# A change to a kernel

A Trainium2 kernel in Tile for eight cores. Each change is traced through the code before it is run; then its result is given, and at the end why.

## The inputs

From the reference program:

~~~python
kernel_name = 'mk_perceiver_d1_seqx_r2_49ff15'
~~~

The reference program's inputs, by name, type and shape, before any split over the cores:

~~~text
x: bfloat16 [1, 512, 512]
ctx_768: bfloat16 [1, 8192, 384]
L0_xattn_Wq: bfloat16 [512, 1024]
L0_xattn_Wk: bfloat16 [384, 1024]
L0_xattn_Wv: bfloat16 [384, 1024]
L0_xattn_Wo: bfloat16 [1024, 512]
L0_xattn_bo: bfloat16 [512]
L0_attn_Wq: bfloat16 [512, 512]
L0_attn_Wk: bfloat16 [512, 512]
L0_attn_Wv: bfloat16 [512, 512]
L0_attn_Wo: bfloat16 [512, 512]
L0_ffn_router_w: bfloat16 [512, 8]
L0_ffn_w_in: bfloat16 [8, 512, 512]
L0_ffn_b_in: bfloat16 [8, 512]
L0_ffn_w_out: bfloat16 [8, 512, 512]
L0_ffn_b_out: bfloat16 [8, 512]
~~~

## The kernel

This version passes the check below. Lines that stand in the diff are not repeated here, as marked.

~~~python
import math
import ml_dtypes
import numpy as np
import concourse.bass as bass
import concourse.tile as tile
from concourse import mybir
BF = mybir.dt.bfloat16
F32 = mybir.dt.float32
ACT = mybir.ActivationFunctionType
ALU = mybir.AluOpType
GROUPS = [list(range(8))]
NC = 8
EPS = 1e-5
BIG = 3.0e38
def input_shard_spec():
    ax = ("core_a", "core_b", "hbm")
    return {
        "x": (None, ax, None),
        "ctx_768": (None, ax, None),
        "L0_attn_Wq": (ax, None),
        "L0_attn_Wk": (ax, None),
        "L0_attn_Wv": (ax, None),
        "L0_attn_Wo": (ax, None),
    }
def _tables():
    bf = ml_dtypes.bfloat16
    cst = np.zeros((128, 272), np.float32)
    cst[:, 0:128] = np.eye(128)
    for r in range(8):
        for xx in range(16):
            cst[16 * r + xx, 128 + xx] = 1.0
    cst[:, 144:272] = 1.0
    inv = (1.0 / 10000.0 ** (np.arange(0, 32, 2, dtype=np.float32) / np.float32(32))).astype(np.float32)
    pos = np.arange(512, dtype=np.float32)
    fr = np.outer(pos, inv).astype(np.float32)
    cos, sin = np.cos(fr), np.sin(fr)
    rope = np.zeros((8, 128, 4, 64), np.float32)
    sc = -1.0 / math.sqrt(32.0)
    for d in range(128):
        j = d % 32
        f = j % 16
        sg = -1.0 if j < 16 else 1.0
        for r in range(8):
            p = slice(64 * r, 64 * r + 64)
            rope[r, d, 0] = cos[p, f]
            rope[r, d, 1] = sg * sin[p, f]
            rope[r, d, 2] = cos[p, f] * sc
            rope[r, d, 3] = sg * sin[p, f] * sc
    mask = np.zeros((8, 128, 4, 8, 16), np.float32)
    t, r, xx = np.meshgrid(np.arange(4), np.arange(8), np.arange(16), indexing="ij")
    tok = 64 * r + 16 * t + xx
    for c in range(8):
        for i in range(128):
            mask[c, i] = np.where(tok > 64 * c + i % 64, BIG, 0.0)
    return cst.astype(bf), rope.reshape(8, 128, 256), mask.reshape(8, 128, 512).astype(bf)
class Kernel:
    def __init__(self, tc, ins, outs):
        self.tc, self.nc, self.ins, self.outs = tc, tc.nc, ins, outs
    def load(self):
        nc, sp, ins = self.nc, self.sp, self.ins
        cst, rope, mask = _tables()
        cst_d = nc.inline_tensor(cst, name="cst_tab")
        rope_d = nc.inline_tensor(rope, name="rope_tab")
# ... lines 64 to 69 stand in the diff
        A.dma_start(out=self.cst[:], in_=cst_d[:, :])
        self.ctx = [sp.tile([128, 4, 384], BF, tag="cx", name=f"ctx{i}", bufs=2) for i in range(2)]
        cv = ins["ctx_768"][0].rearrange("(k p) c -> p k c", p=128)
        wqv = ins["L0_xattn_Wq"][:, :].rearrange("(c p) n -> p c n", p=128)
        wkv = ins["L0_xattn_Wk"][:, :].rearrange("(c p) n -> p c n", p=128)
        wvv = ins["L0_xattn_Wv"][:, :].rearrange("(c p) n -> p c n", p=128)
        self.wq = sp.tile([128, 4, 1024], BF, tag="wq", name="wq")
        self.wk = [sp.tile([128, 3, n], BF, name=f"wk{n}") for n in (256, 768)]
        self.wv = [sp.tile([128, 3, n], BF, name=f"wv{n}") for n in (256, 768)]
        A.dma_start(out=self.wq[:, :, 0:512], in_=wqv[:, :, 0:512])
        S.dma_start(out=self.ctx[0][:], in_=cv[:, 0:4, :])
# ... lines 81 to 92 stand in the diff
        S.dma_start(out=self.rope[:].rearrange("p a b -> p (a b)"), in_=rope_d[bass.ds(pid, 1), :, :].rearrange("o p f -> (o p) f"))
        self.mask = sp.tile([128, 512], BF, name="mask")
        S.dma_start(out=self.mask[:], in_=mask_d[bass.ds(pid, 1), :, :].rearrange("o p f -> (o p) f"))
        self.wrb = sp.tile([128, 4, 8], BF, name="wrb")
        S.dma_start(out=self.wrb[:], in_=ins["L0_ffn_router_w"][:, :].rearrange("(c p) n -> p c n", p=128))
        self.bin = sp.tile([128, 512], BF, name="bin")
        nc.gpsimd.memset(self.bin[:], 0.0)
        S.dma_start(out=self.bin[0:8, :], in_=ins["L0_ffn_b_in"][:, :])
        self.bout = sp.tile([128, 512], BF, name="bout")
        nc.gpsimd.memset(self.bout[:], 0.0)
        S.dma_start(out=self.bout[0:8, :], in_=ins["L0_ffn_b_out"][:, :])
        self.wo = sp.tile([128, 8, 512], BF, name="wo")
        self.win = [sp.tile([128, 4, 512], BF, name=f"win{e}") for e in range(8)]
        self.wout = [sp.tile([128, 4, 512], BF, name=f"wout{e}") for e in range(6)]
        wov = ins["L0_xattn_Wo"][:, :].rearrange("(c p) n -> p c n", p=128)
        self.bulk = [(self.wo[:, 0:4, :], wov[:, 0:4, :]), (self.wo[:, 4:8, :], wov[:, 4:8, :])]
        self.bulk += [(self.win[e][:], ins["L0_ffn_w_in"][e].rearrange("(c p) n -> p c n", p=128)) for e in range(8)]
        self.bulk += [(self.wout[e][:], ins["L0_ffn_w_out"][e].rearrange("(c p) n -> p c n", p=128)) for e in range(6)]
        self.ident = self.cst[:, 0:128]
        self.sel = self.cst[:, 128:144]
        self.mhalf = sp.tile([128, 1], F32, name="mhalf")
        nc.gpsimd.memset(self.mhalf[:], -0.5)
        self.id32 = sp.tile([64, 64], F32, name="id32")
        nc.gpsimd.tensor_copy(self.id32[:], self.cst[0:64, 0:64])
        self.wr = sp.tile([128, 4, 8], F32, name="wr")
        nc.gpsimd.tensor_copy(self.wr[:], self.wrb[:])
    def late_weights(self):
        w = self.sp.tile([128, 2, 4, 512], BF, tag="wq", name="wout67")
        for e in (6, 7):
            self.wout.append(w[:, e - 6])
            self.bulk.append((w[:, e - 6], self.ins["L0_ffn_w_out"][e].rearrange("(c p) n -> p c n", p=128)))
    def load_bulk(self, behind):
        if not self.bulk:
            return
        dst, src = self.bulk.pop(0)
        d = self.nc.sync.dma_start(out=dst, in_=src)
        self.after(d, behind)
    def after(self, late, early):
        self.tc.add_manual_dep(late.ins, early.ins.name, mybir.DependencyInfo(mybir.DependencyClass.Sync, mybir.DependencyReason.DATA), reason="paced load")
    def wcol(self, w, c, j):
        return w[0][:, c, 128 * j : 128 * j + 128] if j < 2 else w[1][:, c, 128 * j - 256 : 128 * j - 128]
# ... lines 134 to 158 stand in the diff
        xt = sp.tile([128, 4, 64], BF, name=f"xt{tag}")
        nc.vector.tensor_copy(xt[:].rearrange("p c t -> p (c t)"), ps[:, 0:256])
        if not fp32:
            return xt
        x32 = sp.tile([128, 4, 64], F32, name=f"x32{tag}")
        nc.scalar.copy(x32[:].rearrange("p c t -> p (c t)"), ps[:, 0:256])
# ... lines 165 to 203 stand in the diff
        ps = self.kvbank(BF)
        for g in range(2):
            for c in range(4):
                o = (4 * g + c) * 128
                nc.tensor.transpose(ps[:, o : o + 128], self.aw[:, g, 128 * c : 128 * c + 128], self.ident)
        nc.vector.tensor_copy(wt[:, 0].rearrange("p c o -> p (c o)"), ps[:, 0:512])
        nc.vector.tensor_copy(wt[:, 1].rearrange("p c o -> p (c o)"), ps[:, 512:1024])
        dv = self.wt[:].rearrange("p g c w (r o) -> p g (c w) r o", r=8)
        sv = wt[:].rearrange("p g c (w o) -> p g (c w) o", w=2)
# ... lines 213 to 224 stand in the diff
        for c in range(3):
            nc.tensor.matmul(ps[:], lhsT=self.wcol(self.wk, c, j), rhs=self.ctxT[i][:, c, :], start=c == 0, stop=c == 2)
        self.KT[j, i] = self.sp.tile([128, 512], BF, tag=f"KT{i}", name=f"KT{i}", bufs=2)
        nc.vector.tensor_copy(self.KT[j, i][:], ps[:])
    def proj_v(self, j, i, ps=None):
        nc = self.nc
        ps = self.kvbank() if ps is None else ps
        for k in range(4):
            for c in range(3):
                nc.tensor.matmul(ps[:, 128 * k : 128 * k + 128], lhsT=self.ctxT[i][:, c, 128 * k : 128 * k + 128], rhs=self.wcol(self.wv, c, j), start=c == 0, stop=c == 2)
        self.V[j, i] = self.sp.tile([128, 4, 2, 65], BF, tag=f"V{i}", name=f"V{i}", bufs=2)
        nc.gpsimd.memset(self.V[j, i][:, :, :, 64:65], 1.0)
        nc.vector.tensor_copy(self.V[j, i][:, :, :, 0:64], ps[:].rearrange("p (k a d) -> p k a d", k=4, a=2))
    def alloc_kv(self):
        sp = self.sp
        self.KT, self.V = {}, {}
        self.recv = [sp.tile([128, 4, 256], BF, name=f"recv{j}") for j in range(8)]
        self.wt = sp.tile([128, 2, 4, 2, 512], BF, tag="wt", name="wtall")
        self.wrot = sp.tile([128, 4, 2, 512], BF, name="wrot")
        self.OT = [sp.tile([128, 64], BF, name=f"OT{j}") for j in range(8)]
    def qk(self, u):
        nc = self.nc
        j, hq, kp = u // 8, (u // 4) % 2, u % 4
        s = self.sbank()
        for i in range(2):
            k = 2 * kp + i
            for a in range(2):
                p = slice(64 * a, 64 * a + 64)
                q = self.qall[j // 4][p, :, 64 * (j % 4) + 32 * hq : 64 * (j % 4) + 32 * hq + 32].rearrange("p r (t x) -> p t r x", t=2)
                nc.tensor.matmul(s[:, a, 256 * i : 256 * i + 256], lhsT=self.KT[j, k // 4][p, 128 * (k % 4) : 128 * (k % 4) + 128], rhs=q, start=True, stop=True)
        P = self.sp.tile([128, 2, 512], BF, tag="P", name="P", bufs=4)
        self.exps[u] = nc.scalar.activation(out=P[:], in_=s[:], func=ACT.Exp, scale=0.125)
        self.P[u] = P
    def pv(self, u, cc):
        nc = self.nc
        j, hq, kp = u // 8, (u // 4) % 2, u % 4
        if kp == 0:
            self.O = self.obank()
        P, O = self.P.pop(u), self.O
        for i in range(2):
            k = 2 * kp + i
            for a in range(2):
                for t in range(2):
                    o = 65 * (2 * t + a)
                    nc.tensor.matmul(O[:, o : o + 65], lhsT=P[:, a, 256 * i + 128 * t : 256 * i + 128 * t + 128], rhs=self.V[j, k // 4][:, k % 4, a, :], start=(k == 0 and a == 0 and t == 0), stop=(k == 7), skip_group_check=True)
        if kp == 3:
            if hq == 0:
                self.osb = self.sp.tile([128, 4, 4, 64], BF, tag="osb", name="osb", bufs=2)
            osb = self.osb
            ov = O[:, 0:260].rearrange("p (t a f) -> p t a f", t=2, a=2)
            nc.vector.tensor_copy(osb[:, 2 * hq : 2 * hq + 2, 0:2, :], ov[:, :, :, 0:64])
            nc.vector.tensor_copy(osb[:, 2 * hq : 2 * hq + 2, 2:4, :], ov[:, :, :, 64:65].to_broadcast([128, 2, 2, 64]))
            if hq == 1:
                inc = cc.remote_dma_broadcast_einops(self.recv[j][:], osb[:].rearrange("p t a f -> p t (a f)"), remote_sem=cc.sems[j], rearrange="R (S p) t f -> S (R p) t f")
                cc.wait_inc(cc.sems[j], inc, acquire=[self.recv[j][:]])
    def combine(self, j):
        nc = self.nc
        ps = self.kvbank()
        r = self.recv[j]
        for g in (1, 0):
            for t in range(4):
                nc.tensor.matmul(ps[:, 64 * g + 16 * t : 64 * g + 16 * t + 16], lhsT=r[:, t, 128 * g : 128 * g + 128], rhs=self.sel, start=True, stop=True)
        rinv = self.sp.tile([128, 64], F32, tag="rinv", name="rinv", bufs=2)
        if True:
            cb = self.sp.tile([128, 128], F32, tag="comb", name="comb", bufs=2)
            nc.vector.tensor_copy(cb[:], ps[:, 0:128])
            nc.vector.reciprocal(rinv[:], cb[:, 64:128])
            nc.vector.tensor_tensor(self.OT[j][:], cb[:, 0:64], rinv[:], op=ALU.mult)
# ... lines 293 to 350 stand in the diff
        self.wo_mm(7)
        self.x1 = self.sp.tile([64, 512], F32, tag="x1", name="x1")
        nc.scalar.copy(self.x1[:], self.wops[0:64, :])
# ... lines 354 to 409 stand in the diff
        def pv(n):
            a, b = n // 2, n % 2
            v = vall[:].rearrange("p t (b u a d) -> p t b u a d", b=2, u=2, a=4)
            for t in range(4):
                nc.tensor.matmul(O[:, 64 * n : 64 * n + 64], lhsT=PT[n][:, 128 * t : 128 * t + 128], rhs=v[:, t, b, :, a, :], start=t == 0, stop=t == 3)
        def norm(lo, hi):
            nc.vector.reciprocal(R[:, 2 * lo : 2 * hi], L[:, 2 * lo : 2 * hi])
            ov = O[:].rearrange("p (a b f) -> p b a f", a=4, b=2)
            rv = R[:].rearrange("p (a b) -> p b a", b=2)
            for u in range(2):
                p = slice(64 * u, 64 * u + 64)
# ... lines 421 to 468 stand in the diff
        nc.vector.max(out=top[:], in_=lg[0:64, 0:8])
        nm = sp.tile([64, 1], F32, name="nm")
        nc.vector.tensor_scalar(nm[:], top[:, 0:1], -1.0, None, ALU.mult)
        ex = sp.tile([64, 8], F32, name="ex")
        es = sp.tile([64, 1], F32, name="es")
        nc.scalar.activation(out=ex[:], in_=lg[0:64, 0:8], func=ACT.Exp, bias=nm[:], accum_out=es[:])
        mk = sp.tile([64, 8], F32, name="mk")
        nc.vector.scalar_tensor_tensor(out=mk[:], in0=lg[0:64, 0:8], scalar=top[:, 1:2], in1=ex[:], op0=ALU.is_ge, op1=ALU.mult)
        er = sp.tile([64, 1], F32, name="er")
# ... lines 478 to 508 stand in the diff
                    for u in range(2):
                        e = 2 * b + u
                        for d in range(4):
# ... lines 512 to 520 stand in the diff
    def expert_in(self, b, xt, H):
        nc = self.nc
        for u in range(2):
            e = 2 * b + u
            for d in range(4):
                o = H[:, 256 * u + 64 * d : 256 * u + 64 * d + 64]
                nc.tensor.matmul(o, lhsT=self.bin[:, 128 * d : 128 * d + 128], rhs=self.ident[:, e : e + 1].to_broadcast([128, 64]), start=True, stop=False)
                for c in range(4):
                    nc.tensor.matmul(o, lhsT=self.win[e][:, c, 128 * d : 128 * d + 128], rhs=xt[:, c, :], start=False, stop=c == 3)
    def expert_act(self, b, H, Gs):
        nc, sp = self.nc, self.sp
        hg = sp.tile([128, 2, 4, 64], BF, tag="hg", name="hg", bufs=2)
        nc.scalar.activation(out=hg[:].rearrange("p e d i -> p (e d i)"), in_=H, func=ACT.Gelu_apprx_tanh)
        hh = sp.tile([128, 2, 4, 64], BF, tag="P", name="hh", bufs=4)
        for u in range(2):
            nc.vector.tensor_tensor(hh[:, u], hg[:, u], Gs[:, 2 * b + u, :].unsqueeze(1).to_broadcast([128, 4, 64]), op=ALU.mult)
# ... lines 537 to 553 stand in the diff
                self.moe()
def kernel(tc: tile.TileContext, ins: dict, outs: list) -> None:
    Kernel(tc, ins, outs).run()
~~~

## The check

Each version is built for the chip and then run in the instruction-level simulator with its race detector on. The run must end, and the outputs must be finite and agree with the reference within bounds. A version can fail by a data race, a semaphore race, a deadlock, NaN or inf, wrong values, a read of memory that it has not written, or a refusal by the build. The simulator fills memory that was never written with NaN and refuses most reads of bytes that still belong to an earlier tile. Tile gives a tile its slot at its first write; tiles of one tag take their slots in the order in which the code first writes them, while other ready work may be reordered; a deadlock over slots is found when the kernel is built.

## Change 1, to the kernel above

~~~diff
--- before.py
+++ after.py
@@ -64,6 +64,8 @@
         mask_d = nc.inline_tensor(mask, name="mask_tab")
         S, A = nc.sync, nc.scalar
         pid = nc.sync.partition_id()
+        self.junk = sp.tile([128, 512], BF, name="junk")
+        nc.vector.memset(self.junk[:], 0.0)
         self.x0 = sp.tile([64, 512], BF, name="x0")
         S.dma_start(out=self.x0[:], in_=ins["x"][0])
         self.cst = sp.tile([128, 272], BF, name="cst")
@@ -81,12 +83,12 @@
         A.dma_start(out=self.wk[0][:], in_=wkv[:, :, 0:256])
         S.dma_start(out=self.ctx[1][:], in_=cv[:, 4:8, :])
         A.dma_start(out=self.wv[0][:], in_=wvv[:, :, 0:256])
-        S.dma_start(out=self.wq[:, :, 512:1024], in_=wqv[:, :, 512:1024])
         S.dma_start(out=self.wk[1][:], in_=wkv[:, :, 256:1024])
         S.dma_start(out=self.wv[1][:], in_=wvv[:, :, 256:1024])
         self.aw = sp.tile([128, 2, 512], BF, name="aw")
         for k, n in enumerate(("Wq", "Wk", "Wv", "Wo")):
             S.dma_start(out=self.aw[64 * (k % 2) : 64 * (k % 2) + 64, k // 2, :], in_=ins[f"L0_attn_{n}"][:, :])
+        S.dma_start(out=self.wq[:, :, 512:1024], in_=wqv[:, :, 512:1024])
         self.bo = sp.tile([64, 512], BF, name="bo")
         S.dma_start(out=self.bo[:], in_=ins["L0_xattn_bo"][:].unsqueeze(0).to_broadcast([64, 512]))
         self.rope = sp.tile([128, 4, 64], F32, name="rope")
@@ -134,25 +136,30 @@
     def kvbank(self, dt=F32):
         return self.pp.tile([128, 512 if dt is F32 else 1024], dt, tag="kv", name="kvb", bufs=1)
     def sbank(self):
-        return self.pp.tile([128, 2, 512], F32, tag="s", name="sb", bufs=3)
+        return self.ps.tile([128, 2, 512], F32, tag="s", name="sb", bufs=3)
     def obank(self):
         return self.pp.tile([128, 512], F32, tag="o", name="ob", bufs=1)
-    def layernorm(self, src, tag, fp32=False, bank=None, fill=0):
+    def bank(self):
+        return self.ps.tile([128, 512], F32, tag="b", name="bk", bufs=6)
+    def warm(self, n, d):
+        for _ in range(n):
+            self.nc.tensor.matmul(d, lhsT=self.junk[:, 0:128], rhs=self.junk[:], start=True, stop=True)
+    def layernorm(self, src, tag, fp32=False, sb=None, fill=0):
         nc, sp = self.nc, self.sp
         st = sp.tile([64, 6], F32, name=f"st{tag}")
         nc.vector.bn_stats(out=st[:], in_=src)
         mv = sp.tile([64, 2], F32, name=f"mv{tag}")
         nc.vector.bn_aggr(out=mv[:], in_=st[:])
-        rs = sp.tile([64, 1], F32, name=f"rs{tag}")
         ve = sp.tile([64, 1], F32, name=f"ve{tag}")
         nc.vector.tensor_scalar(ve[:], mv[:, 1:2], EPS, None, ALU.add)
+        rs = sp.tile([64, 1], F32, name=f"rs{tag}")
         nc.gpsimd.tensor_tensor(rs[:], ve[:], self.mhalf[0:64, :], op=ALU.pow)
         dt = F32 if fp32 else BF
         xn = sp.tile([64, 512], dt, tag="xf" if fp32 else "xn", name=f"xn{tag}")
-        nc.vector.tensor_scalar(xn[:], src, mv[:, 0:1], rs[:], ALU.subtract, ALU.mult)
+        nc.vector.tensor_scalar(xn[:], src if sb is None else sb, mv[:, 0:1], rs[:], ALU.subtract, ALU.mult)
         if fill:
-            self.warm(fill)
-        ps = self.kvbank(dt)
+            self.warm(fill, self.obank()[:])
+        ps = self.obank()[:] if fp32 else self.obank()[:].bitcast(BF)
         ident = self.id32[:] if fp32 else self.ident[0:64, 0:64]
         for c in range(4):
             nc.tensor.transpose(ps[:, 64 * c : 64 * c + 64], xn[:, 128 * c : 128 * c + 128], ident)
@@ -165,39 +172,29 @@
         return xt, x32
     def front(self):
         nc, sp = self.nc, self.sp
-        xt = self.layernorm(self.x0[:], "a")
-        self.qall = []
-        ps = self.sbank()
-        for h in range(2):
-            for d in range(4):
-                for c in range(4):
-                    nc.tensor.matmul(ps[:, h, 64 * d : 64 * d + 64], lhsT=self.wq[:, c, 512 * h + 128 * d : 512 * h + 128 * d + 128], rhs=xt[:, c, :], start=c == 0, stop=c == 3)
-            qm = sp.tile([128, 256], BF, name=f"qm{h}")
-            nc.vector.tensor_copy(qm[:], ps[:, h, 0:256])
-            qa = sp.tile([128, 8, 256], BF, name=f"qall{h}")
-            self.allgather(qa[:], qm[:])
-            self.qall.append(qa)
-    def ctx_transpose(self):
+        self.qm = [sp.tile([128, 256], BF, name=f"qm{h}") for h in range(2)]
+        self.qall = [sp.tile([128, 8, 256], BF, tag=f"qall{h}", name=f"qall{h}") for h in range(2)]
+        self.xta = self.layernorm(self.x0[:], "a", fill=10)
+    def proj_q(self, h, cc):
+        nc = self.nc
+        ps = self.kvbank()
+        for d in range(4):
+            for c in range(4):
+                nc.tensor.matmul(ps[:, 64 * d : 64 * d + 64], lhsT=self.wq[:, c, 512 * h + 128 * d : 512 * h + 128 * d + 128], rhs=self.xta[:, c, :], start=c == 0, stop=c == 3)
+        nc.vector.tensor_copy(self.qm[h][:], ps[:, 0:256])
+        inc = cc.remote_dma_broadcast_einops(self.qall[h][:], self.qm[h][:], remote_sem=cc.sems[10 + h], repeat="R p f -> S p R f")
+        cc.wait_inc(cc.sems[10 + h], inc, acquire=[self.qall[h][:]])
+    def ctx_transpose(self, i):
         nc, sp = self.nc, self.sp
-        self.ctxT = [sp.tile([128, 3, 512], BF, name=f"ctxT{i}") for i in range(2)]
-        for i in range(2):
+        self.ctxT[i] = sp.tile([128, 3, 512], BF, name=f"ctxT{i}")
+        for c in range(3):
             ps = self.sbank()[:].rearrange("p a n -> p (a n)").bitcast(BF)
-            for c in range(3):
-                for k in range(4):
-                    o = 512 * c + 128 * k
-                    nc.tensor.transpose(ps[:, o : o + 128], self.ctx[i][:, k, 128 * c : 128 * c + 128], self.ident)
-                if c % 2 == 0:
-                    nc.vector.tensor_copy(self.ctxT[i][:, c, :], ps[:, 512 * c : 512 * c + 512])
-                else:
-                    nc.scalar.copy(self.ctxT[i][:, c, :], ps[:, 512 * c : 512 * c + 512])
-    def exchange(self, dst, src, **kw):
-        tc = self.tc
-        with tc.collective(replica_groups=GROUPS, shared_outs=[dst], sems=1) as cc:
-            (recv,) = cc.sems
-            inc = cc.remote_dma_broadcast_einops(dst, src, remote_sem=recv, **kw)
-            cc.wait_inc(recv, inc, acquire=[dst])
-    def allgather(self, dst, src):
-        self.exchange(dst, src, repeat="R p f -> S p R f")
+            for k in range(4):
+                nc.tensor.transpose(ps[:, 128 * k : 128 * k + 128], self.ctx[i][:, k, 128 * c : 128 * c + 128], self.ident)
+            if c % 2 == 0:
+                nc.vector.tensor_copy(self.ctxT[i][:, c, :], ps[:, 0:512])
+            else:
+                nc.scalar.copy(self.ctxT[i][:, c, :], ps[:, 0:512])
     def weights_exchange(self, cc):
         nc, sp = self.nc, self.sp
         wt = sp.tile([128, 2, 4, 128], BF, name="wtl")
@@ -213,12 +210,10 @@
         for h in range(2):
             inc = cc.remote_dma_broadcast_einops(dv[:, h], sv[:, h], remote_sem=cc.sems[8 + h], repeat="R p m o -> S p m R o")
             cc.wait_inc(cc.sems[8 + h], inc, acquire=[self.wt[:, h]])
-    def rotated_weights(self):
-        for c in range(4):
-            sv = self.wt[:, 0, c].rearrange("p w (h u j) -> p (w h) u j", u=2, j=16)
-            dv = self.wrot[:, c].rearrange("p w (h u j) -> p (w h) u j", u=2, j=16)
-            for u in range(2):
-                self.nc.gpsimd.tensor_copy(dv[:, :, u, :], sv[:, :, 1 - u, :])
+    def rotated_weights(self, c, u):
+        sv = self.wt[:, 0, c].rearrange("p w (h u j) -> p (w h) u j", u=2, j=16)
+        dv = self.wrot[:, c].rearrange("p w (h u j) -> p (w h) u j", u=2, j=16)
+        self.nc.vector.tensor_copy(dv[:, :, u, :], sv[:, :, 1 - u, :])
     def proj_k(self, j, i, ps=None):
         nc = self.nc
         ps = self.kvbank() if ps is None else ps
@@ -293,58 +288,59 @@
     def cross(self):
         nc, tc = self.nc, self.tc
         self.exps, self.P = {}, {}
-        for f in (self.proj_k, self.proj_v):
-            b = self.sbank()
+        self.ctxT = [None, None]
+        shared = [r[:] for r in self.recv] + [self.wt[:]] + [q[:] for q in self.qall]
+        with tc.collective(replica_groups=GROUPS, shared_outs=shared, sems=12) as cc:
+            self.proj_q(0, cc)
             for i in range(2):
-                f(0, i, b[:, i, :])
-        with tc.collective(replica_groups=GROUPS, shared_outs=[r[:] for r in self.recv] + [self.wt[:]], sems=10) as cc:
-            with tc.manual_schedule(engines={mybir.EngineType.PE}):
-                self.qk(0)
-                for s in range(32):
-                    j, r = s // 4, s % 4
-                    for u in (2 * s + 1, 2 * s + 2):
-                        if u < 64:
-                            self.qk(u)
-                    if r == 0 and j > 1:
-                        self.combine(j - 2)
-                    if s == 30:
-                        self.combine(6)
-                    if s > 0:
-                        self.pv(2 * s - 1, cc)
-                    if j < 7:
-                        (self.proj_k if r < 2 else self.proj_v)(j + 1, r % 2)
-                    elif s == 31:
-                        self.wops = self.kvbank()
-                        self.residual()
-                        for m in range(7):
-                            self.wo_mm(m)
-                    self.pv(2 * s, cc)
-                    if s == 1:
-                        self.weights_exchange(cc)
-                    if s == 16:
-                        self.rotated_weights()
-                    if s >= 6:
-                        self.load_bulk(self.exps[2 * s])
-                self.pv(63, cc)
+                self.ctx_transpose(i)
+                self.proj_k(0, i)
+            self.qk(0)
+            for s in range(32):
+                j, r = s // 4, s % 4
+                for u in (2 * s + 1, 2 * s + 2):
+                    if u < 64:
+                        self.qk(u)
+                if s == 0:
+                    self.proj_v(0, 0)
+                    self.proj_v(0, 1)
+                if r == 0 and j > 1:
+                    self.combine(j - 2)
+                if s == 30:
+                    self.combine(6)
+                if s > 0:
+                    self.pv(2 * s - 1, cc)
+                if j < 7:
+                    (self.proj_k if r < 2 else self.proj_v)(j + 1, r % 2)
+                self.pv(2 * s, cc)
+                if s == 1:
+                    self.weights_exchange(cc)
+                if s == 4:
+                    self.proj_q(1, cc)
+                    self.late_weights()
+                if 17 <= s < 25:
+                    self.rotated_weights((s - 17) // 2, (s - 17) % 2)
+                if s >= 6:
+                    self.load_bulk(self.exps[2 * s])
+            self.pv(63, cc)
+            self.wops = self.kvbank()
+            self.residual()
+            for m in range(7):
+                self.wo_mm(m)
     def residual(self):
         for b in (self.x0, self.bo):
             self.nc.tensor.matmul(self.wops[0:64, :], lhsT=self.ident[0:64, 0:64], rhs=b[:], start=b is self.x0, stop=False)
     def wo_mm(self, m):
         self.nc.tensor.matmul(self.wops[0:64, :], lhsT=self.OT[m][:], rhs=self.wo[:, m, :], start=False, stop=m == 7)
-    def warm(self, n):
-        if n:
-            d = self.sbank()
-            for _ in range(n):
-                self.nc.tensor.matmul(d[:, 0, :], lhsT=self.wo[:, 0, 0:128], rhs=self.wo[:, 1, :], start=True, stop=True)
     def combine7(self):
         nc = self.nc
-        self.warm(6)
+        self.warm(2, self.bank()[:])
         ps = self.obank()
         r = self.recv[7]
         for g in (1, 0):
             for t in range(4):
                 nc.tensor.matmul(ps[:, 64 * g + 16 * t : 64 * g + 16 * t + 16], lhsT=r[:, t, 128 * g : 128 * g + 128], rhs=self.sel, start=True, stop=True)
-        self.warm(2)
+        self.warm(3, self.bank()[:])
         rinv = self.sp.tile([128, 64], F32, tag="rinv", name="rinv", bufs=2)
         nc.vector.reciprocal(rinv[:], ps[:, 64:128])
         nc.vector.tensor_tensor(self.OT[7][:], ps[:, 0:64], rinv[:], op=ALU.mult)
@@ -354,56 +350,59 @@
     def self_attn(self, cc):
         nc, sp, tc = self.nc, self.sp, self.tc
         kall, vall = self.kall, self.vall
-        xt = self.layernorm(self.wops[0:64, :], "b", fill=7)
+        xt = self.layernorm(self.wops[0:64, :], "b", sb=self.x1[:], fill=9)
         wt, wr = self.wt, self.wrot
-        qk = sp.tile([128, 2, 4, 64], BF, name="qk")
+        qk = [sp.tile([128, 4, 64], BF, name=f"qk{u}") for u in range(2)]
         def proj(u):
-            s = self.sbank()
-            t = sp.tile([128, 2, 4, 64], F32, tag="rt", name="rt")
+            ts = []
             for g, w in ((0, wt[:, 0]), (1, wr)):
+                s = self.bank()
+                t = sp.tile([128, 4, 64], F32, tag=f"rt{g}", name=f"rt{g}")
                 for d in range(4):
                     for c in range(4):
-                        nc.tensor.matmul(s[:, g, 64 * d : 64 * d + 64], lhsT=w[:, c, u, 128 * d : 128 * d + 128], rhs=xt[:, c, :], start=c == 0, stop=c == 3)
+                        nc.tensor.matmul(s[:, 64 * d : 64 * d + 64], lhsT=w[:, c, u, 128 * d : 128 * d + 128], rhs=xt[:, c, :], start=c == 0, stop=c == 3)
                 tab = self.rope[:, (2 if u == 0 else 0) + g, :].unsqueeze(1).to_broadcast([128, 4, 64])
-                nc.vector.tensor_tensor(t[:, g], s[:, g, 0:256].rearrange("p (c i) -> p c i", c=4), tab, op=ALU.mult)
-            nc.vector.tensor_tensor(qk[:, u], t[:, 0], t[:, 1], op=ALU.add)
+                nc.vector.tensor_tensor(t[:], s[:, 0:256].rearrange("p (c i) -> p c i", c=4), tab, op=ALU.mult)
+                ts.append(t)
+            nc.vector.tensor_tensor(qk[u][:], ts[0][:], ts[1][:], op=ALU.add)
         proj(1)
-        inc = cc.remote_dma_broadcast_einops(kall[:], qk[:, 1].rearrange("p c i -> p (c i)"), remote_sem=cc.sems[0], repeat="R p f -> S p R f")
-        ps = self.obank()
+        inc = cc.remote_dma_broadcast_einops(kall[:], qk[1][:].rearrange("p c i -> p (c i)"), remote_sem=cc.sems[0], repeat="R p f -> S p R f")
+        proj(0)
+        ps = self.bank()
         for c in range(4):
             nc.tensor.matmul(ps[0:64, :], lhsT=xt[:, c, :], rhs=wt[:, 1, c, 0, :], start=c == 0, stop=c == 3)
-        vs = sp.tile([64, 512], BF, name="vs")
+        vs = sp.tile([64, 512], BF, tag="vs", name="vs")
         nc.scalar.copy(vs[:], ps[0:64, :])
         inc2 = cc.remote_dma_broadcast_einops(vall[:], vs[:], remote_sem=cc.sems[1], repeat="R (t x) f -> S (R x) t f", sizes={"t": 4})
-        proj(0)
         cc.wait_inc(cc.sems[0], inc, acquire=[kall[:]])
         cc.wait_inc(cc.sems[1], inc2, acquire=[vall[:]])
-        self.warm(3)
+        x2p = self.x2p = self.kvbank()
+        self.warm(3, x2p[:])
         O = self.obank()
         L = sp.tile([128, 8], F32, name="L")
         R = sp.tile([128, 8], F32, name="R")
         on = sp.tile([128, 2, 4, 32], BF, name="on")
         S, PT, PP = {}, {}, {}
         def score(a):
-            S[a] = s = self.sbank()
             p = slice(32 * a, 32 * a + 32)
             for b in range(2):
+                s = S[2 * a + b] = self.bank()
                 for u in range(2):
                     c = 2 * b + u
                     kk = kall[p, :, 64 * c : 64 * c + 64].rearrange("p r (t x) -> p t r x", t=4)
-                    nc.tensor.matmul(s[64 * u : 64 * u + 64, b, :], lhsT=qk[p, 0, c, :], rhs=kk, start=True, stop=True)
+                    nc.tensor.matmul(s[64 * u : 64 * u + 64, :], lhsT=qk[0][p, c, :], rhs=kk, start=True, stop=True)
         def soft(n):
-            s = S[n // 2][:, n % 2, :]
+            s = S[n][:]
             m = sp.tile([128, 1], F32, tag="am", name="am", bufs=4)
             nc.vector.tensor_tensor_reduce(out=s, in0=s, in1=self.mask[:], scale=1.0, scalar=BIG, op0=ALU.add, op1=ALU.min, accum_out=m[:])
             PP[n] = sp.tile([128, 512], BF, tag="P", name="AP", bufs=4)
             nc.scalar.activation(out=PP[n][:], in_=s, func=ACT.Exp, scale=-1.0, bias=m[:], accum_out=L[:, n : n + 1])
         def trans(n):
-            pt = S[n // 2][:, n % 2, :].bitcast(BF)
+            pt = S[n][:].bitcast(BF)
             for t in range(4):
                 nc.tensor.transpose(pt[:, 128 * t : 128 * t + 128], PP[n][:, 128 * t : 128 * t + 128], self.ident)
             PT[n] = sp.tile([128, 512], BF, tag="APT", name="APT", bufs=4)
-            if n in (6, 4):
+            if n in (4, 6):
                 nc.scalar.copy(PT[n][:], pt[:, 0:512])
             else:
                 nc.vector.tensor_copy(PT[n][:], pt[:, 0:512])
@@ -421,48 +420,51 @@
                 nc.vector.tensor_tensor(on[p, :, lo:hi, :], ov[p, :, lo:hi, 32 * u : 32 * u + 32], rv[p, :, lo:hi].unsqueeze(3).to_broadcast([64, 2, hi - lo, 32]), op=ALU.mult)
         for a in range(3):
             score(a)
-        for n in range(3):
+        for n in range(4):
             soft(n)
         trans(0)
-        soft(3)
+        self.warm(1, x2p[:])
         trans(1)
+        soft(4)
         score(3)
-        soft(4)
         trans(2)
         pv(0)
         soft(5)
+        self.warm(1, x2p[:])
         trans(3)
         pv(1)
         soft(6)
+        self.warm(1, x2p[:])
         trans(4)
         pv(2)
         soft(7)
+        self.warm(1, x2p[:])
         trans(5)
         pv(3)
+        nc.tensor.matmul(x2p[0:64, :], lhsT=self.id32[:], rhs=self.x1[:], start=True, stop=False)
+        trans(6)
         pv(4)
-        trans(6)
         pv(5)
-        norm(0, 3)
-        self.warm(2)
         trans(7)
         pv(6)
         pv(7)
-        norm(3, 4)
-        self.x2p = self.kvbank()
-        nc.tensor.matmul(self.x2p[0:64, :], lhsT=self.id32[:], rhs=self.x1[:], start=True, stop=False)
-        pt = self.sbank()[:].rearrange("p a n -> p (a n)").bitcast(BF)
+        norm(0, 4)
+        pt = self.bank()[:].bitcast(BF)
         for b in range(2):
             nc.tensor.transpose(pt[:, 128 * b : 128 * b + 128], on[:, b].rearrange("p a d -> p (a d)"), self.ident)
         onT = sp.tile([128, 4, 64], BF, name="onT")
         nc.vector.tensor_copy(onT[:].rearrange("p c i -> p (c i)"), pt[:, 0:256])
+        self.warm(1, self.bank()[:])
         for c in range(4):
-            nc.tensor.matmul(self.x2p[0:64, :], lhsT=onT[:, c, :], rhs=wt[:, 1, c, 1, :], start=False, stop=c == 3)
+            nc.tensor.matmul(x2p[0:64, :], lhsT=onT[:, c, :], rhs=wt[:, 1, c, 1, :], start=False, stop=c == 3)
         self.x2 = sp.tile([64, 512], F32, tag="xb", name="x2")
-        nc.scalar.copy(self.x2[:], self.x2p[0:64, :])
+        nc.scalar.copy(self.x2[:], x2p[0:64, :])
     def moe(self):
         nc, sp, tc = self.nc, self.sp, self.tc
-        xt, x32 = self.layernorm(self.x2p[0:64, :], "c", fp32=True, fill=7)
+        xt, x32 = self.layernorm(self.x2p[0:64, :], "c", fp32=True, sb=self.x2[:], fill=9)
         lg = self.kvbank()
+        H = [self.bank() for b in range(4)]
+        self.expert_in(0, xt, H[0][:])
         for c in range(4):
             nc.tensor.matmul(lg[0:64, 0:8], lhsT=x32[:, c, :], rhs=self.wr[:, c, :], start=c == 0, stop=c == 3)
         top = sp.tile([64, 8], F32, name="top")
@@ -478,31 +480,26 @@
         nc.vector.reciprocal(er[:], es[:])
         gate = sp.tile([64, 8], BF, name="gate")
         nc.vector.tensor_scalar(gate[:], mk[:], er[:], None, ALU.mult)
-        hs = [self.sbank() for _ in range(2)]
-        H = [hs[b // 2][:, b % 2, :] for b in range(4)]
-        self.expert_in(0, xt, H[0])
-        self.expert_in(1, xt, H[1])
-        self.expert_in(2, xt, H[2])
+        self.expert_in(1, xt, H[1][:])
+        self.expert_in(2, xt, H[2][:])
         G = self.obank()
         for e in range(8):
             nc.tensor.matmul(G[:, 64 * e : 64 * e + 64], lhsT=gate[:, e : e + 1].to_broadcast([64, 128]), rhs=self.ident[0:64, 0:64], start=True, stop=True)
-        gt = self.sbank()
-        nc.tensor.matmul(gt[0:8, 0, 0:64], lhsT=gate[:], rhs=self.ident[0:64, 0:64], start=True, stop=True)
+        gt = self.bank()
+        nc.tensor.matmul(gt[0:8, 0:64], lhsT=gate[:], rhs=self.ident[0:64, 0:64], start=True, stop=True)
         Gs = sp.tile([128, 8, 64], BF, name="Gs")
         nc.vector.tensor_copy(Gs[:].rearrange("p e i -> p (e i)"), G[:])
         gts = sp.tile([128, 64], BF, name="gts")
         nc.gpsimd.memset(gts[:], 0.0)
-        nc.vector.tensor_copy(gts[0:8, :], gt[0:8, 0, 0:64])
-        self.expert_in(3, xt, H[3])
-        hgs = [self.expert_act(b, H[b], Gs) for b in range(4)]
+        nc.vector.tensor_copy(gts[0:8, :], gt[0:8, 0:64])
+        self.expert_in(3, xt, H[3][:])
+        hgs = [self.expert_act(b, H[b][:], Gs) for b in range(4)]
         Y = [self.kvbank(), self.obank()]
         zs = [slice(256 * z, 256 * z + 256) for z in range(2)]
         for z in range(2):
-            nc.tensor.matmul(Y[z][0:64, 0:256], lhsT=self.id32[:], rhs=self.x2[:, zs[z]], start=True, stop=False, skip_group_check=True)
-        for z in range(2):
-            nc.tensor.matmul(Y[z][0:64, 0:256], lhsT=gts[:], rhs=self.bout[:, zs[z]], start=False, stop=False, skip_group_check=True)
+            nc.tensor.matmul(Y[z][0:64, 0:256], lhsT=gts[:], rhs=self.bout[:, zs[z]], start=True, stop=False, skip_group_check=True)
         oall = self.oall
-        ob = sp.tile([64, 2, 256], BF, name="ob")
+        ob = [sp.tile([64, 256], BF, name=f"ob{z}") for z in range(2)]
         with tc.collective(replica_groups=GROUPS, shared_outs=[o[:] for o in oall], sems=2) as cc:
             for z in range(2):
                 for b in range(4):
@@ -512,9 +509,9 @@
                             h = d % 2
                             nc.tensor.matmul(Y[z][64 * h : 64 * h + 64, 0:256], lhsT=hgs[b][:, u, d, :], rhs=self.wout[e][:, d, zs[z]], start=(h == 1 and e == 0 and d == 1), stop=(e == 7 and d >= 2), skip_group_check=True)
                 yh = sp.tile([64, 256], F32, tag="yh", name="yh", bufs=2)
-                nc.scalar.copy(yh[:], Y[z][64:128, 0:256])
-                nc.vector.tensor_tensor(ob[:, z], Y[z][0:64, 0:256], yh[:], op=ALU.add)
-                inc = cc.remote_dma_broadcast_einops(oall[z][:], ob[:, z], remote_sem=cc.sems[z], repeat="R p f -> S p R f")
+                nc.vector.tensor_tensor(yh[:], Y[z][64:128, 0:256], self.x2[:, zs[z]], op=ALU.add)
+                nc.vector.tensor_tensor(ob[z][:], Y[z][0:64, 0:256], yh[:], op=ALU.add)
+                inc = cc.remote_dma_broadcast_einops(oall[z][:], ob[z][:], remote_sem=cc.sems[z], repeat="R p f -> S p R f")
                 cc.wait_inc(cc.sems[z], inc, acquire=[oall[z][:]])
                 eng = nc.sync if z == 0 else nc.scalar
                 eng.dma_start(out=self.outs[0][0].rearrange("(r p) f -> p r f", r=8)[:, :, zs[z]], in_=oall[z][:])
@@ -537,17 +534,16 @@
         return hh
     def run(self):
         tc = self.tc
-        with tc.sbuf_pool(name="sb", bufs=1) as self.sp, tc.psum_pool(name="ps", bufs=1) as self.pp:
+        with tc.sbuf_pool(name="sb", bufs=1) as self.sp, tc.psum_pool(name="ps", bufs=1) as self.pp, tc.manual_schedule(engines={mybir.EngineType.PE}):
             self.load()
             self.alloc_kv()
-            self.front()
-            self.ctx_transpose()
-            self.late_weights()
-            self.cross()
-            self.kall = self.sp.tile([128, 8, 256], BF, tag="cx", name="kall", bufs=2)
-            self.vall = self.sp.tile([128, 4, 512], BF, tag="cx", name="vall", bufs=2)
-            self.oall = [self.sp.tile([64, 8, 256], BF, tag=f"qall{z}", name=f"oall{z}") for z in range(2)]
-            with tc.manual_schedule(engines={mybir.EngineType.PE}):
+            with tc.psum_pool(name="ps2", bufs=1) as self.ps:
+                self.front()
+                self.cross()
+            with tc.psum_pool(name="ps3", bufs=1) as self.ps:
+                self.kall = self.sp.tile([128, 8, 256], BF, tag="cx", name="kall", bufs=2)
+                self.vall = self.sp.tile([128, 4, 512], BF, tag="cx", name="vall", bufs=2)
+                self.oall = [self.sp.tile([64, 8, 256], BF, tag=f"qall{z}", name=f"oall{z}") for z in range(2)]
                 with tc.collective(replica_groups=GROUPS, shared_outs=[self.kall[:], self.vall[:]], sems=2) as cc:
                     self.combine7()
                     self.self_attn(cc)
~~~

### Trace

1. Hunks in order.
 - load: new `junk` [128,512] BF (1024 B), zeroed on VectorE; the DMA of the second `wq` half moves behind `aw`.
 - Banks: `sbank` moves to pool `ps`; new `bank` (tag b, 6 bufs); `warm(n, d)` reads `junk`; `layernorm` takes `sb` and uses `obank`.
 - front, `proj_q`, `ctx_transpose`: the allgather is inlined with sems 10 and 11; transposes take one `sbank` per c.
 - `rotated_weights(c, u)` runs on VectorE.
 - cross: one collective, sems=12, holding everything; `late_weights` at s=4; `wops` after `pv(63)`.
 - combine7, self_attn: single banks, `qk` and `rt` split, new order, `x2p` taken early.
 - moe: `H` in four banks; x2 is added on VectorE; `ob` is split.
 - run: PE manual order over everything; pools ps2, then ps3.

2. PSUM space. `pp` holds kv (1 bank) and o (1). ps2 holds 3 × 2 = 6, total 8. ps3 holds 6 × 1, total 8, and opens only after the ps2 block ends. Eight banks exist.

3. SBUF bytes per partition, since the total is large. Load tiles: x0 1024, cst 544, cx 2·4096, wq 8192, wk and wv 12288, aw 2048, bo, rope and mask 3072, wrb 64, bin and bout 2048: 37472. wo 8192, win 32768, wout 24576: 103008. recv 16384, wt 16384, wrot 8192, OT 1024: 144992. qall 8192, ctxT 6144, KT 4096, V 4·1056 = 4224, P 8192, osb 4096: 179936. wtl 2048, id32 256, wr 128, mhalf 32, LN smalls 384, xn 1024, xf 2048, xt 1536, x32 1024, x1 and x2 4096, qm 1024, junk 1024: 194560. comb 1024, rinv 512, rt 2048, qk 1024, vs 1024, L, R, on and am 704, APT 4096, onT 512: 205504. Router smalls 224, Gs 1024, gts 128, hg 2048, yh 2048, ob 1024: 212000. The Trainium skill's SBUF size section gives 224 KiB less 16 KiB of descriptor scratch: 212992. It fits by less than 1,000 bytes; a small hidden constant would still fit, but this is tight.

4. Does `warm` read unwritten bytes? `nc.vector.memset(self.junk[:], 0.0)` writes all 512 columns before any PE use. Its destinations are never read before a new `start=True`. In `layernorm`, `self.warm(fill, self.obank()[:])` takes the single o slot, and the next `obank()` needs that tile's release, which depends only on earlier PE matmuls. No cycle arises.

5. First trips of cross. `proj_q(0)` writes 256 columns of kv and copies 256 to `qm[0]`. Each `ctx_transpose` turn writes BF columns 0:512 and copies exactly 0:512. `qk(0)`, `qk(1)`, `qk(2)` fill three sbanks and P[0..2]; `proj_v(0, 0)` and `(0, 1)` come before `pv(0)`, so V[0] exists. At s=1, `qk(3)` and `qk(4)` need exp 0 and 1 done, and P[4] needs `pv(0)`, already earlier on PE. That closes.

6. s=4. `proj_q(1, cc)` is the last reader of `wq`; `late_weights()` follows, so wout67's first write comes after it by the tag. The first read of `qall[1]` is j=4, u=32, issued at s=15, after its `wait_inc(... acquire=[self.qall[h][:]])`. Bulk holds 2+8+6+2 = 18 loads, popped at s=6..23. The second KT slot round, `proj_k(2, 0)` at s=4, needs `qk(7)`, issued at s=3. V[2] at s=6 needs `pv(7)`, issued at s=4.

7. Semaphores: indices 0-7 for recv, 8-9 for weights, 10-11 for q; `sems=12` covers them, and each has one broadcast. `shared` includes both qalls, so peers learn that they are ready as for recv. The removed `exchange` took its wait along, and `proj_q` carries the same wait.

8. `rotated_weights`: s=17..24 gives (0,0),(0,1)…(3,1), all eight pieces of `wrot`, before `proj`. The source `wt[:, 0]` was acquired on sem 8.

9. End of cross. `combine(6)` at s=30 needs recv[6], sent after `pv(55)` at s=28. `wops` takes kv after every `proj` and combine, and stays until `bn_stats` and the x1 copy. `x2p = kvbank()` is first written after the `qk` projections, whose input derives from those reads. No wait points backward.

10. Self-attention slots. Scores 0-2 take S[0..5], all six b slots. `score(3)` needs two more: S[0] and S[1], freed by the copies following `trans(0)` and `trans(1)`, both ahead of it on PE. Could `soft(4)` starve? PP[4] needs PP[0], released by `trans(0)`. PP[6] needs PP[2], freed by `trans(2)`; PT[4] needs `pv(0)`; PT[7] needs `pv(3)`, which stands before `trans(7)`. All precede.

11. `warm(1, x2p[:])` clears the bank's bits with start=True. Does any come after the x1 seed? The last in x2p precedes the `id32` matmul; the later one uses `self.bank()`. The seed survives. `pv` groups in O run one after another, so a later start clears bits of finished groups only, and the data stays. Score matmuls with u=0 and 1 share a bank in different quadrants and one row group; a = 0, 1 and 2 take different banks, and `score(3)` reuses those of S[0] and S[1] behind the copies following `trans(0)` and `trans(1)`.

12. `norm(0, 4)`: all L columns and all eight `pv` stand before it; `on` is fully covered.

13. moe. H takes four slots, gt a fifth: within six. `lg` waits for `x2p`'s readers, bn_stats and the x2 copy. Y[z][0:64] opens with the `gts` matmul, start=True; the h=1 half opens at e=0, d=1 and clears only quadrants 64-127. Is the x2 term lost? `yh = Y[z][64:128] + self.x2` puts it back, and `ob` adds the lower half. That VectorE op has one PSUM and one SBUF input; the Trainium skill limits PSUM inputs to one, and the error for differing start partitions concerns SBUF inputs. Writing partitions 0-63 from 64-127 is a shift the removed ScalarE copy also did. In the second add both inputs start at 0.

14. `layernorm` with `sb`: x1 and x2 are full fp32 copies of `wops` and `x2p` rows 0:64, so statistics and values agree. Both copies are issued before the call, so the bytes exist under that name.

15. Weighing: no slot cycle, no unordered access and no lost seed turned up. The riskiest new access is S[6]/S[7] reusing S[0]/S[1], closed by `trans(0)` and `trans(1)` standing before `score(3)` on PE. The residual risks are the SBUF margin of less than 1,000 bytes and how the builder treats pools opened inside the manual schedule. The forecast is a pass.

Verdict before the run: it passes the check (chance of passing: 77 in 100).

### Result

The version passed the check.

## Why change 1 passed

A near version deadlocked:

~~~text
concourse.bass_interp.DeadlockException: Deadlock detected!
Tile vs_1979 (needed by I-1980, InstTensorCopy from kernel.py::375) is waiting for a slot of tag 'vs' (without tag= or offset=, a tile's tag is its name) of pool 'sb' (bufs=1); all of that tag's slots are held by junk_104.
If the tiles on a line above must be live at the same time, raise bufs= for their tag or give some of them another tag.
Core 0, ins I-1981, InstRemoteDMABroadcastHostgenTriggerAnt from kernel.py::376 deadlocked waiting for instruction I-1980, InstTensorCopy from kernel.py::375 to complete in instruction I-1981
[cut]
~~~

From that version to this one:

~~~diff
--- before.py
+++ after.py
@@ -65,5 +65,5 @@
         S, A = nc.sync, nc.scalar
         pid = nc.sync.partition_id()
-        self.junk = sp.tile([128, 512], BF, tag="vs", name="junk")
+        self.junk = sp.tile([128, 512], BF, name="junk")
         nc.vector.memset(self.junk[:], 0.0)
         self.x0 = sp.tile([64, 512], BF, name="x0")
~~~

The near version broke at the life of `junk`. It is written first, by `nc.vector.memset(self.junk[:], 0.0)`, and `warm` reads it as late as `moe`. After the copy into `vs` come `self.warm(3, x2p[:])`, several `self.warm(1, x2p[:])` and the `fill=9` of the layernorm in `moe`.

A tile keeps its slot until its last access, which for `junk` is a read. This version declares `sp.tile([128, 512], BF, name="junk")`, so its tag is its own name and no other printed tile needs that slot.

The near version gave `junk` the tag `vs`, the tag of `vs = sp.tile([64, 512], BF, tag="vs", name="vs")` in a pool with bufs=1. The message says that the tile for `vs` waits while "all of that tag's slots are held by junk_104". The scalar copy into `vs` must therefore wait for the last `warm`. Its matmuls sit on PE, whose order is manual, behind matmuls that need `vall`. `vall` is filled by the broadcast of `vs`, and the message shows that broadcast (I-1981) waiting for the copy (I-1980). That closes the cycle.

The slot holder and the waiting instructions come from the message, the readers and PE order from the code. The separate tag costs 1024 bytes per partition.

On a chip. No chip run of this version is shown, and a pass in the simulator leaves that open.

The trace in hindsight. The forecast was right. No step named the decisive risk: of `junk`, step 4 checks only that it is written before it is read, and step 3 merely counts `junk` and `vs` as two separate 1024-byte tiles.

Step 6 is false twice. "`proj_k(2, 0)` at s=4 needs `qk(7)`, issued at s=3": KT[0,0] is last read by `qk(5)`, issued at s=2. "V[2] at s=6 needs `pv(7)`, issued at s=4": `proj_v(2, 0)` at s=6 needs `pv(5)`, issued at s=3; `pv(7)` gates `proj_v(2, 1)` at s=7. Both slots are freed in time.

The sum of 212000 in step 3 recounts. The result settles that the build finds room and accepts the pools inside the manual schedule.

To carry over. When a change adds a scratch tile that matmuls read throughout the kernel, check that its tag, in a pool with bufs=1, is shared with no tile that must be written before its last reader, above all when PE runs in a manual order.
